# A change to a kernel

A Trainium2 kernel in raw Bass. Each change is traced through the code before it is run; then its result is given, and at the end why.

## The kernel

This version passes the check below. Parts that the changes do not touch are left out, as marked.

~~~python
import itertools
import math
from contextlib import ExitStack
import concourse.bass as bass
from concourse import mybir
F32 = mybir.dt.float32
F32R = mybir.dt.float32r
BF16 = mybir.dt.bfloat16
F16 = mybir.dt.float16
I32 = mybir.dt.int32
ALU = mybir.AluOpType
ACT = mybir.ActivationFunctionType
# ... lines 13 to 24 left out
Z_SCALE = 2.0 ** 11
PROB_SHIFT = 15 * math.log(2.0)
class FfnSems:
    def __init__(self, sem, tag):
# ... lines 29 to 41 left out
        self.sig_done = sem(tag + "sig_done")
# ... lines 43 to 50 left out
        self.wT_done = sem(tag + "wT_done")
# ... lines 52 to 61 left out
class AttentionSems:
    def __init__(self, sem):
# ... lines 64 to 72 left out
        self.qlo_done = sem("a_qlo_done")
# ... lines 74 to 77 left out
        self.phi_done = sem("a_phi_done")
        self.plo_done = sem("a_plo_done")
# ... lines 80 to 82 left out
        self.mix_done = sem("a_mix_done")
# ... lines 84 to 86 left out
        self.fin_done = sem("a_fin_done")
def macaron_kernel(nc, x, Qw, Kw, Vw, Wg, bias_corr, W1, W2, Ws1, Ws2, out):
    B, S, D = x.shape
    E, I, _ = W1.shape
# ... lines 91 to 94 left out
    F = E * I + Ws1.shape[0]
    NCH = F // P
    NC = E * I // P
    QT = S // P
    EG = E // N_GRP
    UN = 2
# ... lines 101 to 104 left out
    PREP = 4
# ... lines 106 to 111 left out
    with ExitStack() as ctx:
# ... lines 113 to 148 left out
        a_mv = sb("a_mv", [P, QT, 2])
# ... lines 150 to 172 left out
        s_sb = sb("s_sb", [P, RING, GT])
# ... lines 174 to 193 left out
        HQ = QT // 2
        prob16 = shared[:].bitcast(F16).rearrange("p (r k s n) -> p r k s n", r=PR, k=QT, s=2)
        pT16 = [w_raw[:, 0:HQ * HQ * P].bitcast(F16).rearrange("p (k s q) -> p k s q", k=HQ, s=2),
                wb[:, 1].rearrange("p c n -> p (c n)")[:, 0:QT * HQ * P].bitcast(F16).rearrange("p (k s q) -> p k s q", k=QT, s=2)]
        uT = s_sb[:, AHEAD:AHEAD + 2, :]
        psum = ctx.enter_context(nc.psum_tensor("psum", [P, 8, 512], F32))
        up_ps = [psum[:, b, :] for b in range(HB)]
        o_ps = [psum[:, 3, :], psum[:, 4, :]]
        tr_ps = psum[:, 5, :]
# ... lines 203 to 223 left out
        u_ps = [psum[:, 7, :], psum[:, 4, :]]
        def prep_ps(b, half):
            if b == 1:
                return (misc_ps, u_ps[0])[half], (misc_ps, u_ps[0])[half]
# ... lines 228 to 239 left out
        FF = [FfnSems(sem, "f0_"), FfnSems(sem, "f1_")]
        AT = AttentionSems(sem)
        def wait(eng, s, value):
            if not (isinstance(value, int) and value <= 0):
                eng.wait_ge(s, value)
# ... lines 245 to 248 left out
        def _(sp):
            sp.dma_start(x_sb[:, 0:TG, :], x_v[:, 0:TG, :]).then_inc(x_in[0], 16)
            sp.dma_start(wg_raw[:], Wg).then_inc(wg_in, 16)
            sp.dma_start(x_sb[:, TG:2 * TG, :], x_v[:, TG:2 * TG, :]).then_inc(x_in[1], 16)
            w1_rows = W1.rearrange("e i h -> (e i) h").rearrange("(c p) h -> p c h", p=P)
            sp.dma_start(w1_raw[:, 0:NC, :], w1_rows).then_inc(w1_in, 16)
            sp.dma_start(w1_raw[:, NC, :], Ws1).then_inc(w1_in, 16)
            sp.dma_start(bias_bc[:], bias_corr.rearrange("(a e) -> a e", a=1).broadcast_to([P, E])).then_inc(bias_in, 16)
            for g in range(2, 4):
                sp.dma_start(x_sb[:, TG * g:TG * (g + 1), :], x_v[:, TG * g:TG * (g + 1), :]).then_inc(x_in[g], 16)
            sp.dma_start(x_sb[:, 4 * TG:NT, :], x_v[:, 4 * TG:NT, :]).then_inc(x_rest, 16)
            sp.dma_start(qk_raw[:, 0, :], Qw).then_inc(small_in, 16)
            sp.dma_start(qk_raw[:, 1, :], Kw).then_inc(small_in, 16)
            sp.dma_start(vw[:], Vw).then_inc(small_in, 16)
            def prob_transpose(b, t):
                half, q0 = t // HQ, (t % HQ) * P
                sp.wait_ge(AT.plo_done, QT * b + t + 1)
                wait(sp, AT.mix_done, 4 * (b - 1) + t // 2 + 1)
                sp.dma_start_transpose(pT16[half].rearrange("p k s q -> p (k s) q")[:, 0:2 * (t + 1), q0:q0 + P],
                                       prob16[:, t % PR].rearrange("p k s n -> p (k s n)")[:, 0:2 * P * (t + 1)]).then_inc(AT.pT_in[t % PR], 16)
            def ffn(phase):
                F = FF[phase]
                def keep(n):
                    sp.wait_ge(F.wT_done, n + 1)
                    row = scratch[phase, bass.ds(n, 1)].rearrange("n e (t p) -> (n e t) p", p=P)
                    sp.dma_start(row, wT[:]).then_inc(F.w_stored, 16)
                def spread(n, u):
                    sp.wait_ge(F.w_stored, 16 * (n + 1))
                    if phase == 1 and isinstance(n, int) and n < UN:
                        if n == 0:
                            sp.wait_ge(FF[0].s_done, NG * NCH)
                        else:
                            sp.wait_ge(AT.mix_done, 4 * B)
                    if not (isinstance(n, int) and n < 2):
                        sp.wait_ge(F.s_done, NCH * (n - 2) + NC)
                    for half in range(2):
                        cs = slice(half * NC // 2, (half + 1) * NC // 2)
                        for e in range(P // I):
                            src = scratch[phase, bass.ds(n, 1)].rearrange("n (c e) t -> (n e) c t", e=P // I)[e:e + 1, cs, :]
                            sp.dma_start(wb[e * I:(e + 1) * I, u, cs], src.broadcast_to([I, NC // 2, GT])).then_inc(F.w_loaded[u][half], 16)
                def store(g):
                    sp.wait_ge(F.res_done, g + 1)
                    sp.dma_start(out_v[:, bass.ds(g * TG, TG), :], x_sb[:, bass.ds(g * TG, TG), :]).then_inc(stored, 16)
                if phase == 1:
# ... lines 293 to 300 stand in the diff
                    spread(n, n % UN)
                    if phase == 1 and n == 2 * UN - 1:
                        store(n - 3)
                with sp.Fori(2, NG // UN) as i:
                    for u in range(UN):
                        keep(i * UN + u)
                        spread(i * UN + u, u)
                        if phase == 1:
                            store(i * UN + u - 3)
                if phase == 1:
                    for g in range(NG - 3, NG):
# ... lines 312 to 314 left out
            sp.wait_ge(stored, 16 * NG)
        @block.gpsimd
        def _(pool):
# ... lines 318 to 332 left out
            def attention_inv(b):
                inv_std(AT, b, a_mv[:, :, 1], a_rstd[:], [(AT.zn_done, 2 * b)])
            def ffn(F):
                def norm_root(g):
                    pool.wait_ge(F.wsum_done, g + 1)
                    wait(pool, F.scw_done, g)
                    nc.gpsimd.tensor_tensor(wroot, wsum, neg_half[:, 0:TG], ALU.pow).then_inc(F.norm_done, 1)
# ... lines 340 to 345 left out
                def x_lo_part(g, u):
                    pool.wait_ge(F.xhi_done, g + 1)
                    nc.gpsimd.tensor_tensor(x_lo[:, u, :], x_f[:, u, :], x_hi[:, u, :].bitcast(F32),
                                            ALU.subtract).then_inc(F.xlo_done, 1)
                def inv(n):
                    inv_std(F, n, var, rstd, [(F.xn_done, n), (F.xn2_done, n)])
                def inv_and_norm_root(g):
                    pool.wait_ge(F.var_done, g + PREP + 1)
                    pool.wait_ge(F.wsum_done, g + 3)
                    pool.wait_ge(F.xn_done, g + PREP)
                    pool.wait_ge(F.xn2_done, g + PREP)
# ... lines 357 to 359 left out
                    for m in range(AHEAD):
                        lo_part(m, m)
                def start():
                    inv(0)
                    inv(1)
                    x_lo_part(0, 0)
                    norm_root(0)
                    inv(2)
                    x_lo_part(1, 1)
                    inv(3)
# ... lines 370 to 390 stand in the diff
                        for c in range(NCH):
                            j = u * NCH + c
                            if c == 1 and not last:
# ... lines 394 to 401 stand in the diff
                    body(0, False)
                    with pool.Fori(1, NG // UN - 1) as i:
                        body(i, False)
                    body(NG // UN - 1, True)
                return start, start_behind, lead, run
            def attention(start_behind):
                A = AT
                def z16_lo(b, half):
                    pool.wait_ge(A.z16hi_done, 2 * b + half + 1)
                    ts = slice(half * HQ, (half + 1) * HQ)
                    z16 = zn16[b % 3]
                    nc.gpsimd.tensor_tensor(z16[:, 1, ts, :], zn[:, ts, :], z16[:, 0, ts, :], ALU.subtract).then_inc(A.z16lo_done, 1)
                def prob_lo(b, t):
                    pool.wait_ge(A.phi_done, QT * b + t + 1)
                    whole = prob[:, t % PF, 0:(t + 1) * P].rearrange("p (k n) -> p k n", n=P)
                    nc.gpsimd.tensor_tensor(prob16[:, t % PR, 0:t + 1, 1, :], whole, prob16[:, t % PR, 0:t + 1, 0, :],
# ... lines 418 to 432 stand in the diff
            start0()
            run0()
            attention(start_behind1)
            lead1()
            run1()
        @block.scalar
        def _(sc):
            copy = lambda o, i, scale=1.0: nc.scalar.activation(o, i, ACT.Copy, scale=scale)
            sc.dma_start(w2_raw[:, 0:NC, :].rearrange("h c (j i) -> h (c j) i", i=I),
                         W2.rearrange("e h i -> h e i")).then_inc(w2_in, 16)
# ... lines 443 to 445 left out
            def normalise(F, g, t):
                if t == 0:
                    sc.wait_ge(F.shift_done, g + 1)
                    wait(sc, F.xnT_done, g)
                ins = nc.scalar.activation(xn[:, t, :], x_sb[:, bass.ds(g * TG + t, 1), :].rearrange("p t d -> p (t d)"),
                                           ACT.Identity, bias=shift[:, t:t + 1], scale=rstd[:, t:t + 1])
                if t == TG // 2 - 1:
                    ins.then_inc(F.xn_done, 1)
                if t == TG - 1:
                    ins.then_inc(F.xn2_done, 1)
            def ffn(F, phase):
# ... lines 457 to 461 left out
                def x_hi_copy(g, u):
                    sc.wait_ge(F.xf_done, g + 1)
                    wait(sc, F.up_done, NCH * (g - 1))
                    if phase == 1 and isinstance(g, int) and g < UN:
                        sc.wait_ge(AT.sc_done, QT * (B - 1))
                    copy(x_hi[:, u, :], x_f[:, u, :]).then_inc(F.xhi_done, 1)
                def lgT_copy(g):
                    sc.wait_ge(F.lgT_done, g - PREP + 2)
                    wait(sc, F.lg_done, g)
                    copy(lgT[:], strips_ps).then_inc(F.lgT_copied, 1)
                def sigmoid_of_strips(g, u, src):
                    sc.wait_ge(F.lg_done, g + 1)
                    wait(sc, F.wsum_done, g - 1)
                    nc.scalar.activation(scores[:, u], src.rearrange("p (t e) -> p t e", t=TG)[:, :, 0:E],
                                         ACT.Sigmoid).then_inc(F.sig_done, 1)
                def sigmoid(g, u, src, by_exp=False):
                    sc.wait_ge(F.lg_done, g + 1)
                    wait(sc, F.wsum_done, g - 1)
                    nc.scalar.activation(scores[:, u].rearrange("p t e -> p (t e)"), src[:, 0:TG * E],
                                         ACT.Exp if by_exp else ACT.Sigmoid, scale=-1.0 if by_exp else 1.0).then_inc(F.sig_done, 1)
                def wT_copy(g, src):
                    sc.wait_ge(F.scwT_done, g + 1)
                    wait(sc, F.w_stored, 16 * g)
                    copy(wT[:], src[0:E * TG, 0:P]).then_inc(F.wT_done, 1)
# ... lines 486 to 495 left out
                def first_half(n):
                    for t in range(TG // 2):
                        normalise(F, n, t)
                def opening():
# ... lines 500 to 502 left out
                    x_copy(0, 0, tr_ps)
# ... lines 504 to 507 left out
                    x_copy(1, 1, tr_ps)
# ... lines 509 to 513 left out
                    wT_copy(0, wT_ps)
                    first_half(2)
                    x_copy(2, 0, tr_ps)
                    sigmoid(2, 0, lg_ps)
                    weights_hi(4)
                    first_half(3)
                    x_copy(3, 1, tr_ps)
                    attention_matrix()
                    lead(0)
                    wT_copy(1, wT_ps)
                    for c in range(1, AHEAD):
# ... lines 525 to 540 stand in the diff
                    for u in range(UN):
                        g = i * UN + u
                        for c in range(NCH):
                            j = u * NCH + c
                            if c == 0 and not (first and u == 0):
                                oT_copy(g - 1, 1 - u)
                            if c == 2 and not last:
                                lgT_copy(g + 3)
                            if c == 3 and not last:
                                sigmoid_of_strips(g + 3, 1 - u, lg_ps)
                            if c in (4, 5) and not last:
                                for t in range((c - 4) * 2, (c - 4) * 2 + 2):
                                    normalise(F, g + PREP, t)
                            if c == 6 and not last:
                                x_hi_copy(g + 2, u)
                            if c == 7 and not last:
                                wT_copy(g + 2, wT_ps)
                            if c == 8 and not last:
                                x_copy(g + PREP, u, tr_ps)
                            if not (last and j + AHEAD >= UN * NCH):
# ... lines 561 to 570 left out
            def attention(close_ffn, start_ffn, lead_ffn):
                A = AT
# ... lines 573 to 578 left out
                def uT_copy(b, half):
                    sc.wait_ge(A.mix_done, 4 * b + 2 * half + 2)
                    wait(sc, A.out_done, 2 * (b - 1) + half + 1)
                    copy(uT[:, half, :], u_ps[half], scale=1.0 / Z_SCALE).then_inc(A.uT_done, 1)
                def exp(b, t, u):
                    m = QT * b + t
                    sc.wait_ge(A.max_done, m + 1)
                    wait(sc, A.plo_done, m + 1 - PF)
                    w = (t + 1) * P
                    nc.scalar.activation(prob[:, t % PF, 0:w], sc_ps[t % 2][:, 0:w], ACT.Exp, bias=nmax[:, u, t:t + 1], scale=Z_SCALE ** -2,
# ... lines 589 to 591 left out
                    wait(sc, A.pT_in[t % PR], 16 * (2 * b + t // PR))
                    copy(prob16[:, t % PR, 0:t + 1, 0, :], prob[:, t % PF, 0:(t + 1) * P].rearrange("p (k n) -> p k n", n=P)).then_inc(A.phi_done, 1)
                def z16_hi(b, half):
                    sc.wait_ge(A.zn_done, 2 * b + half + 1)
                    wait(sc, A.mix_done, 4 * (b - 2))
                    ts = slice(half * HQ, (half + 1) * HQ)
                    copy(zn16[b % 3][:, 0, ts, :], zn[:, ts, :]).then_inc(A.z16hi_done, 1)
                def begin(k):
                    if k == 8:
                        z_hi_copy(0, 0, 0, misc_ps)
                    if k == 11:
# ... lines 603 to 608 stand in the diff
                        for t in range(QT):
                            if t == 0 and b == 0:
                                close_ffn()
                            if t == 1 and b > 0:
                                uT_copy(b - 1, 0)
# ... lines 614 to 620 stand in the diff
                                    q_hi_copy(b + 1, 1 - u, q_at.index(t), prep_ps(b + 1, q_at.index(t))[1])
                            exp(b, t, u)
# ... lines 623 to 634 stand in the diff
                        sc.wait_ge(A.pT_in[r], 16 * 2 * B)
# ... lines 636 to 642 stand in the diff
                sc.wait_ge(wt_done, w + 1)
                src = wt_ps[w]
                flat = lambda a, k: a[:, 4 * k:4 * k + 4, :].rearrange("p c n -> p (c n)")
                if w < 2:
                    copy(flat(w1_hi, w), src).then_inc(wt_hi, 1)
                elif w < 4:
                    for n, c in enumerate(WHOLE):
                        if c // 4 == w - 2:
                            copy(w2_f[:, n, :], src[:, (c % 4) * P:(c % 4 + 1) * P])
                    copy(flat(w2_hi, w - 2), src).then_inc(wt_hi, 1)
                else:
# ... lines 654 to 656 left out
            def attention_matrix():
                copy(identb[:], ident[:]).then_inc(m_copied, 1)
                sc.wait_ge(m_done, 1)
                copy(m_f[:], o_ps[1][:, 0:P], scale=float(D) ** -0.5).then_inc(m_copied, 1)
# ... lines 661 to 663 left out
            opening0, _, _, run0, close0 = ffn(FF[0], 0)
            _, start1, lead1, run1, close1 = ffn(FF[1], 1)
# ... lines 666 to 672 left out
        def _(v):
# ... lines 674 to 676 left out
            nc.vector.memset(cand[:, :, E:E + 4], ABSENT).then_inc(FF[0].stat, 1)
            nc.vector.memset(scw[:, E:, :], 0.0).then_inc(FF[0].stat, 1)
            n_const = 2
            v.wait_ge(FF[0].stat, n_const)
# ... lines 681 to 701 left out
            def norm_eps(S_, n, mv_, tiles, base, out_, scale=1.0):
                v.wait_ge(S_.stat, base + (n + 1) * (2 * tiles))
                nc.vector.tensor_scalar(out_, mv_[:, 0:tiles, 1], LN_EPS, scale, ALU.add, ALU.mult).then_inc(S_.var_done, 1)
            def ffn(F, phase):
                base = n_const if phase == 0 else 0
                STEPS = (2, 6, 5, 5, 4, 5, 3, 4, 1, 0)
                N_ROUTE = sum(STEPS)
                def home(g, beyond):
                    return on_sb if phase == 1 and isinstance(g, int) and g <= beyond else on_ps
                def bias_copy(tiles):
                    nc.vector.tensor_copy(tiles.bias, bias_bc[:]).then_inc(F.bias_done, 1)
                def norm_shift(g):
# ... lines 714 to 716 left out
                    nc.vector.scalar_tensor_tensor(shift[:], home(g, PREP).mv[:, :, 0], -1.0, rstd[:, 0:TG],
                                                   ALU.mult, ALU.mult).then_inc(F.shift_done, 1)
                def stats(g, tiles):
                    norm_stats(F, bn, g * TG, tiles)
                def mean(g):
                    wait(v, F.shift_done, g)
                    norm_mean(F, g, bn, home(g, PREP).mv, TG, base)
                    norm_eps(F, g, home(g, PREP).mv, TG, base, var)
                def normalise(g, t):
                    v.wait_ge(F.shift_done, g + 1)
                    wait(v, F.xnT_done, g)
                    ins = nc.vector.tensor_scalar(xn[:, t, :], x_sb[:, bass.ds(g * TG + t, 1), :].rearrange("p t d -> p (t d)"),
                                                  rstd[:, t:t + 1], shift[:, t:t + 1], ALU.mult, ALU.add)
                    if t == TG - 1:
                        ins.then_inc(F.xn2_done, 1)
                def route(g, u, part):
                    done = [sum(STEPS[:part])]
                    score = scores[:, u]
                    T = home(g, PREP - 2)
                    first_on_ps = PREP - 1 if phase == 1 else 0
# ... lines 737 to 741 left out
                    def newton(part_, into=None):
                        if part_ == 0:
                            do(nc.vector.scalar_tensor_tensor(inv_u[:], T.inv, -0.5, score, ALU.mult, ALU.mult))
                        if part_ == 1:
                            do(tt(inv_w[:] if into is None else into, inv_u[:], T.inv, ALU.mult))
                        if part_ == 2:
                            do(nc.vector.scalar_tensor_tensor(T.inv, inv_w[:], 1.5, T.inv, ALU.add, ALU.mult))
                    if part == 0:
                        v.wait_ge(F.sig_done, g + 1)
                        if phase == 1 and isinstance(g, int) and g < 3:
# ... lines 752 to 758 left out
                        if phase == 1 and isinstance(g, int) and g == first_on_ps:
# ... lines 760 to 842 left out
                    if part == 9:
                        if isinstance(g, int) and g < 2:
                            v.wait_ge(F.norm_done, g + 1)
                        else:
                            v.wait_ge(F.rstd_done, g + PREP - 1)
# ... lines 848 to 862 left out
                def residual(g):
                    v.wait_ge(F.oTr_done, g + 1)
                    xs = x_sb[:, bass.ds(g * TG, TG), :].rearrange("p t d -> p (t d)")
                    nc.vector.scalar_tensor_tensor(xs, tr_ps, 0.5, xs, ALU.mult, ALU.add).then_inc(F.res_done, 1)
                def second_half(n):
                    norm_shift(n)
                    for t in range(TG // 2, TG):
                        normalise(n, t)
# ... lines 871 to 873 left out
                def opening():
                    def statistics(n):
                        v.wait_ge(x_in[n], 16)
                        stats(n, range(TG))
                        mean(n)
# ... lines 879 to 889 left out
                    statistics(3)
                    route_parts(1, 0, 1)
                    weights_lo(2)
                    weights_lo(3)
                    second_half(3)
                    route_parts(1, 2)
                    weights_lo(4)
                    route_parts(1, 3, 4, 5, 6, 7, 8)
                    v.wait_ge(x_rest, 16)
                    for c in range(AHEAD):
# ... lines 900 to 917 stand in the diff
                        tt(m_lo[:], m_f[:], f32(m_hi[:]), ALU.subtract).then_inc(m_ready, 1)
                def lead(c):
                    gate(0, c, c, c, 0)
                    start(17 + c)
                def body(i, first, last, extra):
                    for u in range(UN):
                        g = i * UN + u
                        for c in range(NCH):
                            j = u * NCH + c
                            m = i * (UN * NCH) + j
                            if j + AHEAD < UN * NCH:
                                gate(i, (c + AHEAD) % NCH, m + AHEAD, j + AHEAD, (j + AHEAD) // NCH)
                            elif not last:
                                gate(i + 1, (c + AHEAD) % NCH, m + AHEAD, (j + AHEAD) % (UN * NCH), 0)
                            if not last:
                                if c == 0:
                                    mean(g + PREP)
                                if c == 1:
                                    stats(g + PREP + 1, range(2))
                                if c == 3:
                                    stats(g + PREP + 1, range(2, TG))
                                    norm_shift(g + PREP)
# ... lines 940 to 946 left out
                def run(first_extra, last_extra):
                    body(0, True, False, first_extra)
                    if phase == 1:
                        v.wait_ge(AT.fin_done, 2 * B)
# ... lines 951 to 956 left out
            def attention(close_ffn, start_ffn, lead_ffn):
                A = AT
# ... lines 959 to 962 left out
                def q_lo_part(b, u, half, src):
                    v.wait_ge(A.qhi_done, 2 * b + half + 1)
                    cs = slice(half * 512, half * 512 + 512)
                    tt(q_lo[u][:, cs], src, f32(q_hi[u][:, cs]), ALU.subtract).then_inc(A.qlo_done, 1)
                def row_max(b, t, u):
# ... lines 968 to 971 left out
                    nc.vector.tensor_scalar(nmax[:, u, t:t + 1], raw_max[:, t:t + 1], Z_SCALE ** -2, PROB_SHIFT, ALU.mult, ALU.add
                                            ).then_inc(A.max_done, 1)
                def stats(b, half):
                    norm_stats(A, a_bn, b * QT, range(half * HQ, (half + 1) * HQ))
                def mean(b):
                    wait(v, A.zn_done, 2 * b)
                    norm_mean(A, b, a_bn, a_mv, QT, 0)
                def normalise(b, half):
                    v.wait_ge(A.rstd_done, b + 1)
                    wait(v, A.t_done, 2 * (b - 1) + half + 1)
                    wait(v, A.z16lo_done, 2 * (b - 1) + half + 1)
                    for t in range(half * HQ, (half + 1) * HQ):
                        ins = nc.vector.tensor_scalar(zn[:, t, :], x_sb[:, bass.ds(b * QT + t, 1), :].rearrange("p t d -> p (t d)"),
                                                      a_mv[:, t, 0:1], a_rstd[:, t:t + 1], ALU.subtract, ALU.mult)
                    ins.then_inc(A.zn_done, 1)
                def finish(b, u, half):
                    v.wait_ge(A.exp_done, QT * b + (half + 1) * HQ)
                    nc.vector.reciprocal(rinv[:, half, :], rsum[:, u, half * HQ:(half + 1) * HQ]).then_inc(A.rinv_done, 1)
                    v.wait_ge(A.out_done, 2 * b + half + 1)
                    v.wait_ge(A.rinv_done, 2 * b + half + 1)
                    for t in range(HQ):
                        xs = x_sb[:, bass.ds(b * QT + half * HQ + t, 1), :].rearrange("p t d -> p (t d)")
                        ins = nc.vector.scalar_tensor_tensor(xs, misc_ps[:, t * P:(t + 1) * P], rinv[:, half, t:t + 1], xs,
                                                             ALU.mult, ALU.add)
                    ins.then_inc(A.fin_done, 1)
                def begin(k):
                    if k == 0:
                        v.wait_ge(FF[0].res_done, S // GT)
                        stats(0, 0)
                    if k == 1:
                        stats(0, 1)
                    if k == 2:
                        mean(0)
                    if k == 3:
                        norm_eps(A, 0, a_mv, QT, 0, a_mv[:, :, 1], scale=Z_SCALE ** -2)
                    if k == 6:
                        normalise(0, 0)
                    if k == 8:
                        normalise(0, 1)
                    if k == 9:
                        z_lo_part(0, 0, 0, misc_ps)
                    if k == 12:
# ... lines 1014 to 1019 stand in the diff
                        for t in range(QT):
                            row_max(b, t, u)
                            if t == 0 and b == 0:
                                close_ffn()
# ... lines 1024 to 1042 stand in the diff
                                    q_lo_part(b + 1, 1 - u, q_at.index(t), prep_ps(b + 1, q_at.index(t))[1])
                            if b + 2 < B:
                                if t in (2, 4):
                                    stats(b + 2, t // 2 - 1)
                                if t == 5:
                                    mean(b + 2)
# ... lines 1049 to 1056 stand in the diff
                    finish(b, u, 0)
                    for c in range(AHEAD):
                        lead_ffn(c)
                def end(k):
                    if k == 0:
                        finish(B - 1, (B - 1) % UN, 1)
                return begin, run, end
            opening0, _, _, run0, close0 = ffn(FF[0], 0)
            _, start1, lead1, run1, close1 = ffn(FF[1], 1)
            opening0()
            begin_attention, run_attention, end_attention = attention(close0, start1, lead1)
            run0(nothing, begin_attention)
            run_attention()
            run1(end_attention, nothing)
            close1()
        @block.tensor
        def _(pe):
# ... lines 1074 to 1096 left out
            def ffn(F, phase):
# ... lines 1098 to 1103 left out
                def logits(g, u, dst, wT_copied=0):
                    pe.wait_ge(F.xf_done, g + 1)
                    wait(pe, F.sig_done, g)
                    wait(pe, F.wT_done, wT_copied)
# ... lines 1108 to 1110 left out
                def logit_strips(g, u, wT_copied):
                    pe.wait_ge(F.xf_done, g + 1)
                    wait(pe, F.sig_done, g)
                    wait(pe, F.wT_done, wT_copied)
# ... lines 1115 to 1117 left out
                def logits_transpose(g):
                    pe.wait_ge(F.lgT_copied, g - PREP + 2)
                    nc.tensor.transpose(lg_ps, lgT[:], ident[:]).then_inc(F.lg_done, 1)
                def w_transpose(g, dst, sigmoids=0):
                    pe.wait_ge(F.scw_done, g + 1)
                    wait(pe, F.sig_done, sigmoids)
                    wait(pe, F.wT_done, g)
                    nc.tensor.transpose(dst[:, 0:P], scw[:].rearrange("p e t -> p (e t)"), ident[:]).then_inc(F.scwT_done, 1)
# ... lines 1126 to 1141 left out
                def o_transpose(g, copied):
# ... lines 1143 to 1145 left out
                    for t in range(TG):
                        ins = nc.tensor.transpose(tr_ps[:, t * P:(t + 1) * P], oT[:, t * P:(t + 1) * P], ident[:])
                    ins.then_inc(F.oTr_done, 1)
                def opening():
# ... lines 1150 to 1152 left out
                    xn_transpose(0, tr_ps)
# ... lines 1154 to 1158 left out
                    xn_transpose(1, tr_ps)
# ... lines 1160 to 1162 left out
                    w_transpose(0, wT_ps, sigmoids=2)
                    pe.wait_ge(F.xf_done, 2)
                    xn_transpose(2, tr_ps)
                    logits(2, 0, lg_ps, wT_copied=1)
                    weights_transpose(4)
                    pe.wait_ge(F.xf_done, 3)
                    xn_transpose(3, tr_ps)
                    pe.wait_ge(wt_hi, N_SETS)
                    pe.wait_ge(wt_lo, N_SETS)
                    attention_matrix()
                    for c in range(AHEAD - 1):
                        lead(c)
                    w_transpose(1, wT_ps, sigmoids=3)
                    pe.wait_ge(m_copied, 2)
# ... lines 1177 to 1193 stand in the diff
                    for u in range(UN):
                        g = i * UN + u
                        for c in range(NCH):
                            j = u * NCH + c
                            m = i * (UN * NCH) + j
                            if j + AHEAD < UN * NCH:
                                up(g + (c + AHEAD) // NCH, (c + AHEAD) % NCH, m + AHEAD, j + AHEAD, (j + AHEAD) // NCH)
                            elif not last:
                                up(g + 1, (c + AHEAD) % NCH, m + AHEAD, (j + AHEAD) % (UN * NCH), 0)
                            if c == (2 if phase == 1 and first and u == 0 else 1) and not last:
                                logit_strips(g + 3, 1 - u, wT_copied=g + 2)
                            if c == 3 and not last:
                                logits_transpose(g + 3)
                            if c == 2 and not (first and u == 0):
                                o_transpose(g - 1, NG + 2 if last else g + PREP)
                            if c == 6 and not last:
                                w_transpose(g + 2, wT_ps, sigmoids=g + 4)
                            if c == 7 and not last:
                                wait(pe, F.xf_done, g + PREP)
                                wait(pe, F.res_done, g)
                                xn_transpose(g + PREP, tr_ps)
# ... lines 1215 to 1224 left out
            def attention(close_ffn, start_ffn, lead_ffn):
                A = AT
                N1 = FF[1]
                def z_transpose(b, u, half, dst):
                    pe.wait_ge(A.zn_done, 2 * b + half + 1)
                    for t in range(HQ):
                        ins = nc.tensor.transpose(dst[:, t * P:(t + 1) * P], zn[:, half * HQ + t, :], ident[:])
# ... lines 1232 to 1236 left out
                def score(b, t, u):
                    if t % HQ == 0:
                        pe.wait_ge(A.qlo_done, 2 * b + t // HQ + 1)
                    if t == HQ and 0 < b < B - 2:
                        pe.wait_ge(A.zlo_done, 2 * b + 3)
                    if t == HQ and b == B - 2:
                        pe.wait_ge(A.qlo_done, 2 * b + 3)
                    if t == HQ + 1 and 0 < b < B - 1:
                        pe.wait_ge(A.qlo_done, 2 * b + 4)
# ... lines 1246 to 1254 left out
                def mix(b, pair, part=None):
                    half, first = pair // 2, 2 * pair
                    if part != 1:
# ... lines 1258 to 1261 left out
                        if b == 0 and pair == 0:
                            pe.wait_ge(A.qlo_done, 2 * UN)
                        wait(pe, A.uT_done, 2 * (b - 1) + half + 1)
                    z16 = zn16[b % 3]
                    end = (first % HQ + 2) * P
                    for k in range(HQ if part == 1 else 0, HQ if part == 0 else first + 2):
                        q0 = (first % HQ) * P + max(0, k - first) * P
                        out_, p_hi, p_lo = u_ps[half][:, q0:end], pT16[half][:, k, 0, q0:end], pT16[half][:, k, 1, q0:end]
# ... lines 1270 to 1272 left out
                    if part != 0:
                        ins.then_inc(A.mix_done, 1)
                def values(b, half):
                    pe.wait_ge(A.uT_done, 2 * b + half + 1)
                    wait(pe, A.fin_done, 2 * b + half)
                    for t in range(HQ):
                        ins = mm(misc_ps[:, t * P:(t + 1) * P], uT[:, half, t * P:(t + 1) * P], vw[:], start=True, stop=True)
                    ins.then_inc(A.out_done, 1)
                def begin(k):
                    if k == 8:
                        z_transpose(0, 0, 0, misc_ps)
                    if k == 10:
                        z_transpose(0, 0, 1, u_ps[0])
                    if k == 12:
                        q_product(0, 0, 0, misc_ps)
                    if k == 16:
                        pe.wait_ge(FF[0].s_done, NG * NCH)
                        score(0, 0, 0)
                    if k == 17:
                        score(0, 1, 0)
                        q_product(0, 0, 1, q_ps)
                def run():
                    pe.wait_ge(m_ready, 1)
                    for b in range(B):
                        u = b % UN
                        for t in range(QT):
                            if b > 0 or t > 1:
                                score(b, t, u)
# ... lines 1301 to 1309 stand in the diff
                                if t in q_at:
                                    q_product(b + 1, 1 - u, q_at.index(t), prep_ps(b + 1, q_at.index(t))[1])
                            if b > 0:
                                if t == 0:
                                    mix(b - 1, 0)
                                    mix(b - 1, 1)
                                if t == 2:
                                    mix(b - 1, 2)
                                if t == 3:
                                    values(b - 1, 0)
                                if t in (4, 5):
                                    mix(b - 1, 3, t - 4)
                                if t == 7:
# ... lines 1323 to 1330 stand in the diff
                    pe.wait_ge(A.exp_done, QT * B)
                    lead_ffn(0)
                    mix(b, 2)
                    lead_ffn(1)
                    values(b, 0)
# ... lines 1336 to 1342 stand in the diff
                        values(B - 1, 1)
                    if k == 1:
                        pe.wait_ge(A.fin_done, 2 * B)
                return begin, run, end
            opening0, _, _, run0, close0 = ffn(FF[0], 0)
            _, start1, lead1, run1, close1 = ffn(FF[1], 1)
            opening0()
            begin_attention, run_attention, end_attention = attention(close0, start1, lead1)
            run0(nothing, begin_attention)
            run_attention()
# ... lines 1353 to 1372 left out
~~~

## The check

Each version is built for the chip and then run in the instruction-level simulator with its race detector on. The run must end, and the outputs must be finite and agree with the reference within bounds. A version can fail by a data race, a semaphore race, a deadlock, NaN or inf, wrong values, a read of memory that it has not written, or a refusal by the build. The simulator fills memory that was never written with NaN and refuses most reads of bytes that still belong to an earlier tile.

## Change 1, to the kernel above

~~~diff
--- before.py
+++ after.py
@@ -293,8 +293,10 @@
                     for b in range(B):
                         for t in range(QT):
                             prob_transpose(b, t)
-                            if b == B - 1 and t == HQ:
+                            if b == B - 2 and t == QT - 2:
                                 keep(0)
+                            if b == B - 2 and t == QT - 1:
+                                sp.wait_ge(AT.mix_done, 4 * (B - 2))
                                 spread(0, 0)
                 for n in range(phase, 2 * UN):
                     keep(n)
@@ -370,21 +372,22 @@
                     norm_root(1)
                     lead()
                 def start_behind(b, t):
-                    if (b, t) == (B - 3, QT - 1):
+                    if (b, t) == (B - 3, 3):
                         inv(0)
-                    if (b, t) == (B - 2, 1):
+                    if (b, t) == (B - 2, 0):
                         inv(1)
+                    if (b, t) == (B - 2, 3):
+                        norm_root(0)
                     if (b, t) == (B - 1, 0):
                         inv(2)
-                        norm_root(0)
+                    if (b, t) == (B - 1, 1):
+                        x_lo_part(0, 0)
                     if (b, t) == (B - 1, 2):
-                        x_lo_part(0, 0)
+                        norm_root(1)
                     if (b, t) == (B - 1, 3):
                         x_lo_part(1, 1)
-                    if (b, t) == (B - 1, 6):
+                    if (b, t) == (B - 1, 5):
                         inv(3)
-                    if (b, t) == (B - 1, 7):
-                        norm_root(1)
                 def body(i, last):
                     for u in range(UN):
                         g = i * UN + u
@@ -394,8 +397,8 @@
                                 inv_and_norm_root(g)
                             if c == 6 and not last:
                                 x_lo_part(g + 2, u)
-                            if last and F is FF[0] and j == 4:
-                                attention_inv(0)
+                            if last and F is FF[0] and j in (4, 14):
+                                attention_inv((j - 4) // 10)
                             if not (last and j + AHEAD >= UN * NCH):
                                 lo_part(i * (UN * NCH) + j + AHEAD, (j + AHEAD) % (UN * NCH))
                 def run():
@@ -418,15 +421,14 @@
                                             ALU.subtract).then_inc(A.plo_done, 1)
                 for b in range(B):
                     for t in range(QT):
-                        if b == 0 and t < 2:
-                            z16_lo(b, t)
-                        if b == 0 and t == 2:
-                            attention_inv(1)
+                        if b == 0 and t == 0:
+                            z16_lo(0, 0)
+                            z16_lo(0, 1)
                         if t == 5 and b + 2 < B:
                             attention_inv(b + 2)
                         prob_lo(b, t)
-                        if t in ((2, 3) if b > 0 else (4, 5)) and b + 1 < B:
-                            z16_lo(b + 1, t % 2)
+                        if t in ((2, 3) if b > 0 else (3, 4)) and b + 1 < B:
+                            z16_lo(b + 1, t - (2 if b > 0 else 3))
                         start_behind(b, t)
             start0, _, _, run0 = ffn(FF[0])
             _, start_behind1, lead1, run1 = ffn(FF[1])
@@ -525,16 +527,16 @@
                         lead(c)
                 def start(k):
                     for n in range(PREP):
-                        if k == (1, 3, 9, 16)[n]:
+                        if k == (-3, 2, 10, 15)[n]:
                             first_half(n)
-                        if k == (2, 4, 10, 17)[n]:
+                        if k == (-2, 3, 11, 16)[n]:
                             x_copy(n, n % UN, tr_ps)
-                        if n < 3 and k == (3, 5, 11)[n]:
+                        if n < 3 and k == (-1, 4, 12)[n]:
                             sigmoid(n, n % UN, tr_ps, by_exp=True)
                         if n < 2 and k == (8, 9)[n]:
                             x_hi_copy(n, n)
-                        if n < 2 and k == (12, 16)[n]:
-                            wT_copy(n, (tr_ps, u_ps[0])[n])
+                        if n < 2 and k == (6, 13)[n]:
+                            wT_copy(n, tr_ps)
                 def lead(c):
                     square(c, c)
                 def body(i, first, last, extra):
@@ -603,6 +605,8 @@
                         z_hi_copy(0, 0, 1, u_ps[0])
                     if k == 13:
                         q_hi_copy(0, 0, 0, misc_ps)
+                    if k in (14, 15):
+                        z16_hi(0, k - 14)
                 def run():
                     for b in range(B):
                         u = b % UN
@@ -614,7 +618,7 @@
                             if t == 6 and b > 0:
                                 uT_copy(b - 1, 1)
                             if b + 1 < B:
-                                z_at, z16_at, q_at = ((1, 2), (2, 3), (3, 4)) if b > 0 else ((4, 5), (4, 5), (6, 7))
+                                z_at, z16_at, q_at = ((1, 2), (2, 3), (3, 4)) if b > 0 else ((3, 4), (3, 4), (5, 6))
                                 if t in z_at:
                                     z_hi_copy(b + 1, 1 - u, z_at.index(t), prep_ps(b + 1, z_at.index(t))[0])
                                 if t in q_at:
@@ -623,12 +627,10 @@
                             prob_hi(b, t)
                             if t == 0 and b == 0:
                                 q_hi_copy(b, u, 1, q_ps)
-                            if t < 2 and b == 0:
-                                z16_hi(b, t)
                             if b + 1 < B and t in z16_at:
                                 z16_hi(b + 1, z16_at.index(t))
-                            if b >= B - UN:
-                                start_ffn((b - (B - UN)) * QT + t)
+                            if b >= B - 3:
+                                start_ffn((b - (B - 2)) * QT + t)
                     uT_copy(B - 1, 0)
                     start_ffn(16)
                     for r in range(2):
@@ -636,7 +638,6 @@
                     for c in range(AHEAD - 1):
                         lead_ffn(c)
                     uT_copy(B - 1, 1)
-                    start_ffn(17)
                     lead_ffn(AHEAD - 1)
                 return begin, run
             def weights_hi(w):
@@ -900,18 +901,18 @@
                         lead(c)
                 def start(k):
                     for n in range(PREP + 1):
-                        if k == (0, 2, 8, 14, 16 if phase == 1 else 18)[n]:
+                        if k == ((-5, 0, 8, 13, 17) if phase == 1 else (0, 2, 8, 14, 18))[n]:
                             if n == 0:
-                                v.wait_ge(AT.fin_done, 2 * (B - 3))
+                                v.wait_ge(AT.fin_done, 2 * (B - 5))
                             stats(n, range(TG))
                             if n < PREP:
                                 mean(n)
-                        if n < PREP and k == (1, 3, 9, 15)[n]:
+                        if n < PREP and k == (-3, 2, 10, 15)[n]:
                             second_half(n)
-                    for n, slots in ((0, {6: (0, 1), 7: (2, 3), 8: (4, 5, 6), 9: (7, 8), 10: (9,)}),
-                                     (1, {10: (0,), 11: (1, 2), 12: (3,), 13: (4, 5), 14: (6,), 15: (7, 8), 16 if phase == 1 else 17: (9,)}),
-                                     (2, {16: (0, 1), 17: (2, 3), 18: (4, 5), 19: (6,)} if phase == 1 else
-                                         {18: (0, 1), 19: (2, 3), 20: (4, 5, 6)})):
+                    for n, slots in ((0, {0: (0, 1), 1: (2, 3), 2: (4, 5, 6), 3: (7, 8), 5: (9,)}),
+                                     (1, {5: (0,), 6: (1, 2), 7: (3,), 8: (4, 5), 9: (6,), 10: (7, 8), 12: (9,)}),
+                                     (2, {14: (0, 1), 15: (2, 3), 16: (4, 5), 17: (6,)})) if phase == 1 else (
+                                     (1, {17: (9,)}), (2, {18: (0, 1), 19: (2, 3), 20: (4, 5, 6)})):
                         route_parts(n, *slots.get(k, ()))
                     if phase == 0 and k == 17:
                         v.wait_ge(m_hi_done, 1)
@@ -1014,6 +1015,11 @@
                         z_lo_part(0, 0, 1, u_ps[0])
                     if k == 14:
                         q_lo_part(0, 0, 0, misc_ps)
+                    if k in (10, 11):
+                        stats(1, k - 10)
+                    if k == 13:
+                        mean(1)
+                        norm_eps(A, 1, a_mv, QT, 0, a_mv[:, :, 1], scale=Z_SCALE ** -2)
                 def run():
                     for b in range(B):
                         u = b % UN
@@ -1024,19 +1030,14 @@
                                 v.wait_ge(FF[0].res_done, NG)
                             if t == 0 and b > 1:
                                 finish(b - 2, u, 1)
-                            if t == 0 and b == 0:
-                                stats(1, 0)
-                                stats(1, 1)
                             if t == 1 and b == 0:
                                 q_lo_part(b, u, 1, q_ps)
-                                mean(1)
-                                norm_eps(A, 1, a_mv, QT, 0, a_mv[:, :, 1], scale=Z_SCALE ** -2)
-                            if t in (2, 3) and b == 0:
-                                normalise(1, t - 2)
+                            if t < 2 and b == 0:
+                                normalise(1, t)
                             if t == 3 and b > 0:
                                 finish(b - 1, 1 - u, 0)
                             if b + 1 < B:
-                                z_at, q_at = ((1, 2), (3, 4)) if b > 0 else ((4, 5), (6, 7))
+                                z_at, q_at = ((1, 2), (3, 4)) if b > 0 else ((3, 4), (5, 6))
                                 if t in z_at:
                                     z_lo_part(b + 1, 1 - u, z_at.index(t), prep_ps(b + 1, z_at.index(t))[0])
                                 if t in q_at:
@@ -1049,8 +1050,8 @@
                                     norm_eps(A, b + 2, a_mv, QT, 0, a_mv[:, :, 1], scale=Z_SCALE ** -2)
                                 if t in (6, 7):
                                     normalise(b + 2, t - 6)
-                            if b >= B - UN:
-                                start_ffn((b - (B - UN)) * QT + t)
+                            if b >= B - 3:
+                                start_ffn((b - (B - 2)) * QT + t)
                     b, u = B - 1, (B - 1) % UN
                     finish(b - 1, 1 - u, 1)
                     start_ffn(16)
@@ -1177,17 +1178,16 @@
                     lead(AHEAD - 1)
                 def start(k):
                     for n in range(PREP):
-                        if k == (2, 4, 10, 17)[n]:
+                        if k == (-2, 3, 11, 16)[n]:
+                            if n == 0:
+                                pe.wait_ge(AT.qlo_done, 2 * (B - 2) + 1)
                             wait(pe, F.sig_done, (0, 1, 2, 3)[n])
-                            wait(pe, F.wT_done, (0, 0, 0, 1)[n])
+                            wait(pe, F.wT_done, (0, 0, 1, 2)[n])
                             xn_transpose(n, tr_ps)
-                        if n < 3 and k == (3, 5, 11)[n]:
+                        if n < 3 and k == (-1, 4, 12)[n]:
                             logits(n, n % UN, tr_ps)
-                    if k == 12:
-                        pe.wait_ge(F.sig_done, 3)
-                        w_transpose(0, tr_ps)
-                    if k == 16:
-                        w_transpose(1, u_ps[0])
+                        if n < 2 and k == (6, 13)[n]:
+                            w_transpose(n, tr_ps, sigmoids=n + 2)
                 def lead(c):
                     up(0, c, c, c, 0)
                 def body(i, first, last, extra):
@@ -1301,9 +1301,9 @@
                             if t == 0 and b == 0:
                                 close_ffn()
                             if b + 1 < B:
-                                z_at, q_at = ((0, 1), ()) if b > 0 else ((3, 4), (5, 6))
+                                z_at, q_at = ((0, 1), ()) if b > 0 else ((2, 3), (4, 5))
                                 if t in z_at:
-                                    if b == 0 and t == 3:
+                                    if b == 0 and t == 2:
                                         pe.wait_ge(FF[0].res_done, NG)
                                     wait(pe, A.exp_done, QT * b + t - 1 if b > 0 else 0)
                                     z_transpose(b + 1, 1 - u, z_at.index(t), prep_ps(b + 1, z_at.index(t))[0])
@@ -1323,8 +1323,8 @@
                                     values(b - 1, 1)
                             if b > 0 and b + 1 < B and t in (2, 3):
                                 q_product(b + 1, 1 - u, t - 2, prep_ps(b + 1, t - 2)[1])
-                            if b >= B - UN:
-                                start_ffn((b - (B - UN)) * QT + t)
+                            if b >= B - 3:
+                                start_ffn((b - (B - 2)) * QT + t)
                     b, u = B - 1, (B - 1) % UN
                     mix(b, 0)
                     mix(b, 1)
@@ -1336,7 +1336,6 @@
                     start_ffn(16)
                     lead_ffn(2)
                     mix(b, 3)
-                    start_ffn(17)
                     lead_ffn(AHEAD - 1)
                 def end(k):
                     if k == 0:
~~~

### Trace

1. Diff by hunk.
- SP: `keep(0)` moves to (B-2, QT-2). `spread(0, 0)` moves to (B-2, QT-1) behind `mix_done >= 4*(B-2)`. Touches `wT`, `scratch`, `wb[:, 0]`.
- Pool `start_behind`: `inv`, `norm_root` and `x_lo_part` are re-timed.
- Pool body: `attention_inv(0)` and `(1)` at j = 4, 14. Pool attention: both `z16_lo(0, *)` at t=0, `z16_lo(1, *)` at t=3, 4.
- Scalar `start`: new table from k=-3, both `wT_copy` from `tr_ps`. `begin`: `z16_hi(0, *)` at 14, 15. `run`: start opens at B-3, b=0 preparation one slot earlier, `start_ffn(17)` removed.
- Vector `start`: new tables from k=-5, `fin_done` wait now `2*(B-5)`. `begin`: stats(1) at 10, 11 and mean(1) at 13. `run`: `normalise(1, t)` at t=0, 1.
- PE `start`: `tr_ps` (bank 5) used from k=-2, `qlo_done` guard added, both `w_transpose` to `tr_ps`. `run`: z at 2, 3, q at 4, 5. `start_ffn(17)` removed.

2. Index meaning. k = (b-(B-2))*QT + t. `QT` is 8, since `prob` slots and the k range 0..15 over two batches agree with it. Entry at B-3 gives k=-8..-1, so -5, -3, -2, -1 are (B-3, 3), (B-3, 5), (B-3, 6), (B-3, 7). All are reached on Scalar, Vector and PE. No new table on PE or Scalar has an entry above 16, so removing `start_ffn(17)` loses nothing. Vector still gets k=17 through `lead(0)`, which serves `stats(4)` and route part 6 of group 2.

3. Does `v.wait_ge(AT.fin_done, 2 * (B - 5))` cover the x reads? Groups 0..4 are tiles 0..19, thus batches 0, 1, 2. The wait covers batches 0..B-6. The value of B is not printed; with B=8 it covers exactly 0..2. At (B-3, 3) the finishes issued on Vector number 2*(B-4)+1, so the wait can be met. The Trainium skill says same-engine read after write needs a semaphore; this wait supplies it for B of 8 or more.

4. First FFN group. Vector k=-5 does stats(0), mean(0), giving `var_done` 1. Pool `inv(0)` at (B-3, 3) consumes it. `second_half(0)` at k=-3 makes `shift_done` 1, and Scalar `first_half(0)` at k=-3 waits for it. PE k=-2 transposes, Scalar k=-2 copies, PE k=-1 makes logits, Scalar k=-1 makes `sig_done` 1. Vector k=0 route part 0 waits `sig_done >= 1`. Every producer comes at an equal or earlier slot, with no reverse dependence seen.

5. Group 1 and 2. `inv(1)` at k=0 meets stats(1) at Vector k=0. `second_half(1)` k=2, transpose k=3, sigmoid k=4, route(1) part 0 k=5. `inv(2)` k=8 with stats(2) at 8, second half at 10, transpose 11, sigmoid 12, route(2) at 14. `inv(3)` k=13 with stats(3) at 13; its `xn_done >= 3` was met at k=10.

6. Root and weights. Parts 7, 8 of group 0 at k=3 raise `wsum_done` to 1; Pool `norm_root(0)` at (B-2, 3) follows; part 9 at k=5 waits `norm_done >= 1`. PE `w_transpose(0)` at k=6 needs `scw_done` 1, and Scalar copies at k=6. Group 1: part 8 at k=10, `norm_root(1)` at (B-1, 2), which is k=10, with `scw_done >= 1` from k=5; part 9 at k=12; transpose and copy at k=13.

7. Does `keep(0)` on SP block the probability ring? It waits `wT_done >= 1`, made at Scalar (B-2, 6). `prob_hi(B-2, 6)` waits for the transpose that last read slot 6 % PR, which is queued before `keep(0)`. No cycle. `wT_copy(1)` at k=13 waits `w_stored >= 16`, queued on SP already.

8. `spread(0, 0)` overwrites `wb[:, 0]`. Its new wait 4*(B-2) equals what `prob_transpose(B-2, 7)` waits: 4*(B-3)+3+1. PE issues `mix(B-3, 3, 1)` at (B-2, 5), without needing batch B-2's transposes. The printed `pT16` uses `wb[:, 1]` and `w_raw`, not `wb[:, 0]`. If a `zn16` buffer is there, the wait releases batch B-3's slot and older ones; its allocation is left out.

9. Bank 5 reuse. First use waits `qlo_done >= 2*(B-2)+1`, made by Vector at (B-3, 3) for half 0. Then x(0), logits(0), x(1) after `sig_done` 1, logits(1), w(0) after `sig_done` 2, x(2) after `wT_done` 1, logits(2), w(1) with `sigmoids=3`, x(3) after `wT_done` 2. Each overwrite follows its last reader. `prep_ps` for batches near the end is left out; half 1 of batch B-2 cannot be placed from the printed lines.

10. `x_f` reuse: `x_copy(2)` at k=11 follows `x_lo_part(0, 0)` at k=9; `x_copy(3)` at k=16 follows `x_lo_part(1, 1)` at k=11. `x_hi_copy` keeps slots 8, 9 and its `sc_done` guard.

11. Batch 1 preparation. stats(1) at begin 10, 11 reads tiles 8..15, groups 2 and 3 of phase 0. The last body comes long after; PE waits `res_done` of later groups before transposes whose results Vector waits on. mean(1) at 13 waits `zn_done >= 2`, from normalise(0, 1) at k=8. Pool j=14 then makes `rstd_done` 2. Vector `normalise(1, 0)` at t=0 waits `z16lo_done` 1; Pool does this at its t=0 from Scalar's begin 14. No cycle.

12. PE z at t=2 into `misc_ps`: `q_lo_part(0, 0, 0)` had read it, and `score(0, 0, 0)` waited `qlo_done >= 1`. The FF[0] `res_done >= NG` wait moved along to t=2, after Vector's `close_ffn` at t=0.

13. `z16_hi(0, *)` now writes `zn16[0]` during phase 0's last body, before `close_ffn`. Does it alias a live FFN buffer? Its allocation is left out, so this stays open. Likewise `a_bn` against `bn`: FFN stats(0) at (B-3, 3) now falls between the two halves of batch B-1's statistics; shared storage would spoil them, but the names are separate.

14. `for n, slots in (...) if phase == 1 else (...)` parses as one conditional. Phase 0 keeps part 9 of group 1 at 17 and group 2 at 18..20, as before.

15. Weighing: semaphore chains close with an in-order producer everywhere. The riskiest new access is the early `zn16[0]` write at begin 14, with the bank 5 use at k=-2 next, which the `qlo_done` guard closes. No fault follows from printed lines; remaining doubt is aliasing in omitted allocations, which would show as a race. The forecast is a pass.

Verdict before the run: it passes the check (chance of passing: 66 in 100).

### Result

The version failed with a data race.

~~~text
RaceCondition: Single-core race (core 0)
WRITE(s_sb) without proper synchronization with prior op READ(s_sb) which is Pool instruction #271, but this WRITE is only synchronized with Pool instructions through #270.
Prior Instruction I-929 :  PL TensorTensor wait:S[a_phi_done]>=63 out=[dt.float16@shared_set+4224:[[8192, 128], [256, 7], [1, 128]]] in=[dt.float32@s_sb_set:[[3072, 128], [1, 896]], dt.float16@shared_set+4096:[[8192, 128], [256, 7], [1, 128]]] op=AluOpType.subtract  update:S[a_plo_done]++1
Current Instruction I-4752 : DVE TensorScalarPtr wait:S[f1_up_done]>=1 out=[dt.float32@s_sb_set:[[3072, 128], [1, 512]]] in=[dt.float32@psum_set:[[4096, 128], [1, 512]], 0, dt.float32@wb_set:[[8192, 128], [1, 512]]] op0=AluOpType.max reverse0=False op1=AluOpType.mult reverse1=False apply_transpose=False is_tensor_scalar_addr=False is_scalar_tensor_tensor=True is_tensor_tensor_scan=False negate_second_output=False  update:S[f1_s_done]++1
~~~

## Trying a fix

The message's prior read is Pool's `prob_lo`: its wait `a_phi_done>=63` gives QT * b + t = 62, so b = 7, t = 6 with B = 8. It reads 896 elements from the start of `s_sb`, where `prob` lies. The current write is Vector's first phase 1 `gate`, 512 elements into the same start. Before the change, part 9 of group 1 waited at k=16 for `norm_root(1)`, which Pool issued after `prob_lo(7, 7)`; that wait also released `prob`. The change moves `norm_root(1)` to (B-1, 2) and `inv(3)` to (B-1, 5), both ahead of `prob_lo(7, 6)`. Vector's `finish(7, 1, 0)` reaches Pool only through transposes up to t = 5. A repair must order all four lead gates behind the last two `prob_lo`, each gate behind the one that reads the slot it overwrites. One wait on `plo_done` before them does, and the new schedule stays.

~~~diff
--- before.py
+++ after.py
@@ -1057,4 +1057,5 @@
                     start_ffn(16)
                     finish(b, u, 0)
+                    v.wait_ge(A.plo_done, QT * B)
                     for c in range(AHEAD):
                         lead_ffn(c)
~~~

`plo_done` rises once per `prob_lo`, 64 times in all, so QT * B means that Pool has read both `prob` slots; Pool's own `phi_done` waits bring in Scalar's reads too. No deadlock should follow: `prob_lo(7, 7)` needs Scalar's batch 7 and earlier transposes, never a phase 1 gate. The remaining risk is a second fault behind this one, likely in storage whose allocation is left out, such as the early `zn16[0]` write. A pass is more likely. Chance of passing: 77 in 100.

The patched version passed the check.

The run confirms that the named read and write were the fault, and no second fault shows; the patched version was not run on a chip. The patch cures it and asks slightly more than it must: the first two gates, 512 elements each, touch only the t = 6 slot, so a count of 63 would do for them. "`finish(7, 1, 0)` reaches Pool only through transposes" is wrong: through Scalar's `exp`, `wait(sc, A.plo_done, m + 1 - PF)` reaches it too, also short of t = 6.

## Why change 1 failed

A write over shared bytes must be ordered, by one wait or by a chain of waits, after the last read by another engine. The Trainium skill calls unsynced concurrent access to the same memory a real hazard between independent engines. Before the change no line stated this order; Vector's `norm_done` wait supplied it by Pool's queue order alone. A chip could therefore take gate values for probabilities in the low part (not run).

The trace in hindsight. Step 6 says nothing false, but it is where the fault was missed. It placed "`norm_root(1)` at (B-1, 2)" and checked only that its inputs and its consumer lined up. It never asked what the old place also ordered. Step 5 likewise treated `inv(3)` only as a producer of `rstd_done`.

No step visited the Vector loop `lead_ffn(c)` against Pool's reads of `prob`. PE's `lead_ffn(0)` comes after `mix(b, 0)`, `mix(b, 1)` and a wait for `exp_done >= QT * B`. Scalar's `exp` waits only `plo_done >= m + 1 - PF`, and the two mixes need only the transposes of t=0 to 3, so none of the printed waits makes `up_done` stand in for the read at t=6. That `prob` lies in `s_sb` is printed only by the message, but `uT = s_sb[:, AHEAD:AHEAD + 2, :]` already showed attention data kept there, which made the handover worth tracing.

Step 15's claim that the chains close was therefore false: it covered producers of values and, in steps 9 and 10, the readers of bank 5 and `x_f`, but not Pool's reads of `prob` before Vector overwrites `s_sb`. The aliasing doubt of step 13 named `zn16` and `bn`, neither of them in the message, and the patched version passed with both left as the change has them.

To carry over. When a change moves an instruction earlier on one engine's queue, list the reads and writes it used to stand behind. Then check that whoever waits on its semaphore and afterwards touches those bytes in conflict is still ordered after them, directly or through a chain.
